# A change to a kernel

A Trainium2 kernel in Tile. Each change is traced through the code before it is run; then its result is given, and at the end why.

## The inputs

From the reference program:

~~~python
kernel_name = 'mk_sandwich_d1_jaxref_r8_0d89ff'
~~~

The reference program's inputs, by name, type and shape:

~~~text
L0_attn_x: float32 [16, 256, 128]
L0_attn_w_qkv: float32 [128, 384]
L0_attn_w_out: float32 [128, 128]
L0_attn_b_out: float32 [128]
L0_ffn_ln1_w: float32 [2, 128]
L0_ffn_ln1_b: float32 [2, 128]
L0_ffn_ln2_w: float32 [2, 128]
L0_ffn_ln2_b: float32 [2, 128]
L0_ffn_wq: float32 [2, 128, 128]
L0_ffn_wk: float32 [2, 128, 128]
L0_ffn_wv: float32 [2, 128, 128]
L0_ffn_wo: float32 [2, 128, 128]
L0_ffn_bq: float32 [2, 128]
L0_ffn_bk: float32 [2, 128]
L0_ffn_bv: float32 [2, 128]
L0_ffn_bo: float32 [2, 128]
L0_ffn_gate_w: float32 [2, 128, 8]
L0_ffn_gate_b: float32 [2, 8]
L0_ffn_e_w1: float32 [2, 8, 128, 512]
L0_ffn_e_b1: float32 [2, 8, 512]
L0_ffn_e_w2: float32 [2, 8, 512, 128]
L0_ffn_e_b2: float32 [2, 8, 128]
~~~

## The kernel

This version passes the check below. Parts that the changes do not touch are left out, as marked.

~~~python
import math
from contextlib import ExitStack
import concourse.bass as bass
import concourse.tile as tile
from concourse import mybir
from concourse.masks import make_identity
from concourse._compat import with_exitstack
F32 = mybir.dt.float32
F32R = mybir.dt.float32r
BF16 = mybir.dt.bfloat16
I32 = mybir.dt.int32
AF = mybir.ActivationFunctionType
ALU = mybir.AluOpType
AX = mybir.AxisListType
PSUM = bass.MemoryType.PSUM
B, T, D = 16, 256, 128
H, HD = 16, 8
L, E, DFF = 2, 8, 512
P = 128
NF = DFF // P
EPS = 1e-5
SCALE = 1.0 / math.sqrt(HD)
NEG = -(2.0 ** 100)
# ... lines 24 to 33 stand in the diff
C_BV = C_BK + 1 + L
NVEC = C_BV + L
R_BOUT, R_BO = 0, D
# ... lines 37 to 46 stand in the diff
def sandwich_kernel(
    ctx: ExitStack,
    tc: tile.TileContext,
    x: bass.AP,
    vecs: bass.AP,
    rows: bass.AP,
    wqk: bass.AP,
    wvo: bass.AP,
    gw: bass.AP,
    w_tok: bass.AP,
    w_seq: bass.AP,
    cuts: bass.AP,
    out: bass.AP,
):
    nc = tc.nc
    const = ctx.enter_context(tc.tile_pool(name="const", bufs=1))
    work = ctx.enter_context(tc.tile_pool(name="work", bufs=2))
    small = ctx.enter_context(tc.tile_pool(name="small", bufs=4))
    ps_s = ctx.enter_context(tc.tile_pool(name="ps_s", bufs=1, space=PSUM))
    ps_a = ctx.enter_context(tc.tile_pool(name="ps_a", bufs=1, space=PSUM))
    ps_m = ctx.enter_context(tc.tile_pool(name="ps_m", bufs=2, space=PSUM))
    dram = ctx.enter_context(tc.tile_pool(name="dram", bufs=1, space=bass.MemoryType.DRAM))
    z = [const.tile([P, 2, D], F32, name=f"z_{b}") for b in range(B)]
    hT2 = [const.tile([P, 2 * T], F32, name=f"hT2_{g}") for g in range(B // 2)]
# ... lines 71 to 81 stand in the diff
        nc.sync.dma_start(t, x[b].rearrange("(i p) d -> p i d", p=P))
        return t
    x0 = {b: load_x(b, "x0", 6) for b in range(2)}
    wqk_sb = const.tile([P, 3, 2, P], F32, name="wqk_sb")
    wvo_sb = const.tile([P, 3, 2, D], F32, name="wvo_sb")
    vec = const.tile([P, NVEC], F32, name="vec")
    row = const.tile([P, NROW], F32, name="row")
    gw_sb = const.tile([P, L, E], F32, name="gw_sb")
    nc.scalar.dma_start(wqk_sb[:, 0], wqk[0])
    cuts_sb = work.tile([4, 2, T], F32, tag="pT", name="cuts_sb", bufs=4)
    nc.scalar.dma_start(cuts_sb, cuts)
    nc.scalar.dma_start(vec, vecs)
    ident = const.tile([P, P], F32, name="ident")
    make_identity(nc, ident)
    nhalf = const.tile([P, 4], F32, name="nhalf")
    nc.gpsimd.memset(nhalf, -0.5)
    masks = [const.tile([P, 4, 64], BF16, name=name) for name in ("mask_q", "mask_k")]
    def make_mask(m):
        full = work.tile([P, 4, P], BF16, tag="an", name=f"full_{m}")
        nc.gpsimd.memset(full, 0.0)
        way = 1 - 2 * m
# ... lines 103 to 138 left out
    before = const.tile([P, P], F32, name="before")
    euler = const.tile([P, 1], F32, name="euler")
    zeros = work.tile([P, 4 * D], F32, tag="w1", name="zeros", bufs=3)
# ... lines 142 to 178 left out
    def stats(mv, src, tag):
        for i in range(mv.shape[1]):
            st = small.tile([P, 6], F32, tag="st", name=f"st_{tag}_{i}")
            nc.vector.bn_stats(st, src[:, i])
            nc.vector.bn_aggr(mv[:, i], st)
    def rsqrt_of(mv, tag):
        n = mv.shape[1]
        rs = small.tile([P, n], F32, tag=f"rs{n}", name=f"rs_{tag}")
        root(rs, mv)
        return rs
    def root(rs, mv):
        nc.gpsimd.tensor_scalar(rs, mv[:, :, 1], EPS, None, ALU.add)
        nc.gpsimd.tensor_tensor(rs, rs, nhalf[:, 0 : mv.shape[1]], ALU.pow)
    def scaled(eng, dst, src, mv, rs):
        for i in range(src.shape[1]):
            eng.tensor_scalar(
                dst[:, i], src[:, i], mv[:, i, 0:1], rs[:, i : i + 1], ALU.subtract, ALU.mult
# ... lines 196 to 203 stand in the diff
    TILES = [(None, 0), (0, 0), (0, 2), (None, 4), (0, 4), (0, 6)]
    def ruled(s, m, nj, o):
        for c in range(2):
            for a in range(NA):
                h = slice(64 * a, 64 * a + 64)
                nc.tensor.matmul(
                    s[:, a, :, o + 64 * c : o + 64 * c + 64], pick[h, c], masks[m][h, 0:nj],
                    start=(c == 0), stop=False, skip_group_check=True,
                )
    def scores_max(n, i, mx, tag):
        u, j0 = TILES[n]
# ... lines 215 to 222 stand in the diff
        for j in range(nj):
            for a in range(NA):
                rows_a = slice(64 * a, 64 * a + ROWMAX)
                qs = q[rows_a, j0 + j, 0:P] if u is None else q[rows_a, j0 + j, P:]
                ks = k[rows_a, j0 + j, 0:P] if u is None else k[rows_a, j0 + j]
# ... lines 228 to 230 left out
        nc.vector.tensor_reduce(
            mx[:, 0 if u is None else 1, :, j0 : j0 + nj], s, AX.X, ALU.max
        )
    def scores_exp(n, i, tag, last):
        u, j0 = TILES[n]
        nj = 4 if u is None else 2
        q, k = qk_rows[i % NQ][:, :, 0], qk_rows[i % NQ][:, :, 1]
        sc = ps_s.tile([P, NA, 512], F32, tag=f"s{1 + n % 2 if last else 2}", name=f"s2_{tag}")
        s = sc.rearrange("p a (j q) -> p a j q", j=nj)
        ruled(s, 1, nj, 0)
        for j in range(nj):
            for a in range(NA):
                rows_a = slice(64 * a, 64 * a + ROWMAX + 2)
# ... lines 244 to 251 left out
    def weighted(n, b, p, av, first):
# ... lines 253 to 256 left out
        for j in range(nj):
            for a in range(NA):
# ... lines 259 to 265 left out
                first.add(c)
    LEAD = 10
    NT = len(TILES)
    EARLY, MAIN, LATE = 0, 1, 2
    class Plan:
        def __init__(self):
            self.steps, self.shift = [], 0
        def put(self, slot, fn, phase=LATE):
            self.steps.append((slot + self.shift, phase, len(self.steps), fn))
        def emit(self):
            with tc.manual_schedule():
                for _, _, _, fn in sorted(self.steps, key=lambda s: s[:3]):
                    fn()
    def plan_norm(plan, s, src, dst, tag, eng=None):
        st = {}
        def first():
            st["mv"] = moments(2, tag)
            stats(st["mv"], src(), tag)
        def second():
# ... lines 285 to 291 stand in the diff
        def normed(k):
            if k == 0:
                st["xn"] = work.tile([P, 4, D], F32, tag="xn", name=f"xn_{i}", bufs=1)
            return st["xn"][:, 2 * k : 2 * k + 2]
        def transpose():
            st["pt"] = transposed([st["xn"][:, k] for k in range(4)], f"i{i}")
        def to_hT():
            st["hT"] = work.tile([P, 2 * T], F32, tag="hT", name=f"hT_{i}")
            hT_of(st["hT"], st["pt"])
        def project(w):
            if w == 1:
                st["hl"] = work.tile([P, 4, 2, T], F32, tag="hl", name=f"hl_{i}", bufs=1)
            if i == 0 and w == 0:
                st["pp", w] = ps_a.tile([P, 2, T], F32, tag="a", name=f"pp_{i}_{w}")
            else:
                st["pp", w] = ps_m.tile([P, 2, T], F32, tag="p", name=f"pp_{i}_{w}", bufs=1)
            nc.tensor.matmul(st["pp", w], wqk_sb[:, a, w], st["hT"], start=True, stop=True)
# ... lines 309 to 311 left out
        def high(w):
            nc.scalar.activation(
                st["hl"][:, 2 * w].bitcast(F32R), st["pp", w], AF.Identity, bias=bias(w)
            )
        def low(w):
            nc.vector.scalar_tensor_tensor(
                st["hl"][:, 2 * w + 1], st["pp", w], bias(w), st["hl"][:, 2 * w],
                ALU.add, ALU.subtract,
            )
        def place(k, n):
            q, kk = n // 2, 2 + n % 2
            nc.sync.dma_start(
                qk_rows[(i + k) % NQ][n : P : 8].bitcast(F32),
                st["hl"][:, q : kk + 1 : kk - q, k],
            )
        def values():
            st["pv"] = ps_m.tile([P, 4, D], F32, tag="m", name=f"pv_{i}")
# ... lines 329 to 333 left out
        def to_va():
            v = va[g % NV]
            for r in range(2):
                nc.scalar.copy(
                    v[:, :, 8 * r : 8 * r + 8, 16 * r : 16 * r + 16 : 2],
                    st["pv"][:, :, 64 * r : 64 * r + 64].rearrange("p i (h d) -> p i h d", d=HD),
# ... lines 340 to 348 stand in the diff
                    plan, s0 - 34, lambda k=k: sources(k), lambda k=k: normed(k), f"i{i}_{k}",
                    nc.vector,
# ... lines 351 to 362 stand in the diff
        for n in range(4):
            plan.put(t + n // 2, lambda n=n: place(0, n), (LATE, EARLY)[n // 2])
            plan.put(t + 2 + n // 2, lambda n=n: place(1, n), (LATE, EARLY)[n // 2])
        plan.put(s0 - 2, values)
        plan.put(s0 - 1, to_va, EARLY)
    def plan_sequence(plan, i, a, b, tag, after):
        s0 = NT * i
        st = {}
        first = set()
        def maximum(n):
            if n == 0:
                st["mx"] = small.tile([P, 2, NA, NJ], F32, tag="mx", name=f"mx_{tag}")
            scores_max(n, i, st["mx"], f"{tag}_{n}")
        def transpose_max():
            st["pm"] = ps_m.tile([P, 512], F32, tag="m", name=f"pm_{tag}")
# ... lines 378 to 395 left out
        def evict():
            st["at"] = work.tile([P, 2, T], F32, tag="at", name=f"at_{tag}")
# ... lines 398 to 403 left out
        def inverse():
# ... lines 405 to 408 left out
        def spread():
# ... lines 410 to 415 left out
        def divide():
            nc.gpsimd.tensor_tensor(st["y"], st["y"], st["r"], ALU.mult)
        def project_out():
            po = ps_m.tile([P, 512], F32, tag="m", name=f"po_{tag}")
            for k in range(2):
                nc.tensor.matmul(
                    po[:, k * D : (k + 1) * D], st["y"][:, k * P : (k + 1) * P], wvo_sb[:, a, 1],
                    start=True, stop=True,
                )
            st["po"] = po[:, 0 : 2 * D].rearrange("p (k d) -> p k d", k=2)
        def products(n):
            if n == 0:
                st["av"] = ps_a.tile([P, 2, T], F32, tag="a", name=f"av_{tag}")
            for k in (n, n + 1):
                weighted(k, b, st["p", k], st["av"], first)
        for n in range(NT):
            plan.put(s0 - LEAD + n, lambda n=n: maximum(n), MAIN)
            plan.put(s0 + n, lambda n=n: exps(n), MAIN)
        for n in range(0, NT, 2):
            plan.put(s0 + n + 3, lambda n=n: products(n))
        plan.put(s0 + NT - LEAD, transpose_max)
        plan.put(s0 + NT - LEAD + 1, high_max, EARLY)
# ... lines 438 to 448 stand in the diff
        st = {}
        def stile(k, name, width=1):
            st[name, k] = small.tile(
                [P, n, width], F32, tag=f"{name}{k}_{n}", name=f"{name}{k}_{tag}", bufs=1
            )
            return st[name, k]
        def largest(k):
            src = st["rest", 0] if k else lg
            mk, tmp = stile(k, "mk"), stile(k, "tmp", E)
            nc.vector.tensor_reduce(mk, src, AX.X, ALU.max)
            nc.vector.tensor_tensor(tmp, src, mk.to_broadcast([P, n, E]), ALU.is_equal)
            nc.vector.tensor_tensor(tmp, tmp, io, ALU.mult)
        def place(k):
            nc.vector.tensor_reduce(pos[:, :, k : k + 1], st["tmp", k], AX.X, ALU.min)
            nc.vector.tensor_tensor(
                oh[k], io, pos[:, :, k : k + 1].to_broadcast([P, n, E]), ALU.is_equal
            )
            if k == 0:
                rest = stile(0, "rest", E)
                nc.vector.scalar_tensor_tensor(rest, oh[0], -BIG, lg, ALU.mult, ALU.add)
# ... lines 469 to 480 left out
    def attention_0(plan):
        def after(plan, s, b, po):
            st = {}
            def bias():
                st["x"] = load_x(b, "xr", 2)
                st["ao"] = work.tile([P, 2, D], F32, tag="ao", name=f"ao_{b}")
                bo = row[:, R_BOUT : R_BOUT + D].unsqueeze(1).to_broadcast([P, 2, D])
                nc.vector.tensor_tensor(st["ao"], po(), bo, ALU.add)
            def an():
                st["an"] = work.tile([P, 2, D], F32, tag="an", name=f"an_{b}")
                return st["an"]
            def residual():
                nc.gpsimd.tensor_tensor(st["an"], st["x"], st["an"], ALU.add)
                nc.sync.dma_start(x1_dram[b], st["an"])
            plan.put(s, bias)
            plan_norm(plan, s + 1, lambda: st["ao"], an, f"a{b}")
            plan.put(s + 3, residual)
            plan_norm(plan, s + 4, lambda: st["an"], lambda: z[b], f"z{b}")
        for g in range(B // 2):
# ... lines 500 to 502 left out
            for b in (2 * g, 2 * g + 1):
                if b + 4 < B:
                    def load(b=b):
                        x0[b + 4] = load_x(b + 4, "x0", 6)
                    plan.put(NT * 2 * g - 26 + 2 * (b % 2), load)
                plan_sequence(plan, b, 0, b, f"0_{b}", after)
    def layer_attention(plan, l, i0, finish):
# ... lines 510 to 520 left out
        first = 18 + 6 * l - plan.shift
# ... lines 522 to 524 left out
        def to_hT(dst, pt):
# ... lines 526 to 529 left out
        def after(plan, s, b, po):
            st = {}
            g, k = divmod(b, 2)
            h = hT2[g][:, k * T : (k + 1) * T]
            def residual():
                nc.vector.tensor_tensor(z[b], z[b], po(), ALU.add)
            def zn():
                st["zn"] = work.tile([P, 2, D], F32, tag="x0", name=f"zn{l}_{b}", bufs=6)
                zns[b] = st["zn"]
                return st["zn"]
            def transpose():
                st["pt"] = transposed([st["zn"][:, k] for k in range(2)], f"c{l}_{b}")
            def affine():
                nc.scalar.activation(
                    h, st["pt"], AF.Identity,
                    bias=vec[:, C_LN2B + l : C_LN2B + l + 1],
                    scale=vec[:, C_LN2W + l : C_LN2W + l + 1], accum_out=hs[:, b : b + 1],
                )
# ... lines 548 to 555 stand in the diff
            def biased(k, g=g):
                zk = z[2 * g + k]
# ... lines 558 to 576 stand in the diff
                zt, st["y"][:, i], w_tok2[:, 2 * b + i // 2, i % 2 : i % 2 + 1], zt,
# ... lines 578 to 585 stand in the diff
            st["pg"] = ps_m.tile([P, 512], F32, tag="m", name=f"pg0_{b}")
            for k in range(2):
                nc.tensor.matmul(
                    st["pg"][:, k * E : (k + 1) * E], h[:, k * P : (k + 1) * P], gw_sb[:, 0],
                    start=True, stop=True,
                )
        def logits():
            gb = row[:, R_GB : R_GB + E].unsqueeze(1).to_broadcast([P, 2, E])
            nc.vector.tensor_tensor(
                lg_tok[:, 2 * b : 2 * b + 2],
                st["pg"][:, 0 : 2 * E].rearrange("p (k e) -> p k e", k=2), gb, ALU.add,
            )
# ... lines 598 to 615 stand in the diff
            return st["pos"]
        steps = top2(lg_tok[:, n], oh, w_tok2[:, n], pos(), f"t{g}")
        def both():
            st["m"] = small.tile([P, 4, E], F32, tag="both", name=f"both_{g}", bufs=2)
            nc.vector.tensor_tensor(st["m"], oh[0], oh[1], ALU.add)
        def rank():
            pr = ps_m.tile([P, 512], F32, tag="m", name=f"pr_{g}")
            st["pr"] = pr[:, 0 : 5 * E].rearrange("p (i e) -> p i e", e=E)
            nc.tensor.matmul(
                st["pr"][:, 0:4], before, st["m"], start=True, stop=False, skip_group_check=True
            )
            for i in range(4):
                nc.tensor.matmul(
                    st["pr"][:, i + 1 :], ones,
                    st["m"][:, i : i + 1].to_broadcast([P, 4 - i, E]),
                    start=False, stop=(i == 3), skip_group_check=True,
# ... lines 632 to 725 stand in the diff
        n = (W_2, NW - W_2)[i]
        t = work.tile([P, n], F32, tag=f"w{i}", name=f"w{i}_{tag}", bufs=3)
        nc.sync.dma_start(t, w[bass.ds(e, 1), :, W_2 * i : W_2 * i + n].squeeze(0))
        if i == 0:
            return t[:, 0:DFF], t[:, DFF:n]
        return t[:, 0 : NF * D].rearrange("p (f d) -> p f d", f=NF), t[:, NF * D : n]
    def plan_expert(plan, s, tag, w, number, h_of, done, ahead=5, last=None):
        st = {}
        def first():
# ... lines 735 to 741 stand in the diff
                        p, w1[:, f * P : (f + 1) * P], h_of(), start=True, stop=True
                    )
                for f, p in fs:
                    nc.scalar.activation(st["gs"][:, f], p, AF.Gelu, bias=b1[:, f : f + 1])
        def second():
            po = ps_a.tile([P, 4, D], F32, tag="a", name=f"pe_{tag}")
            st["po"] = po[:, 0:2] if last is None else [po[:, 0:1]]
            if last is not None:
                po2 = ps_m.tile([P, 4, D], F32, tag="p", name=f"pe2_{tag}", bufs=1)
                st["po"].append(po2[:, 0:1])
            for i in range(2):
                for f in range(NF):
                    nc.tensor.matmul(
                        po[:, i] if last is None else st["po"][i][:, 0],
                        st["gs"][:, f, i * P : (i + 1) * P], st["w2"][0][:, f],
                        start=(f == 0), stop=(f == NF - 1),
                    )
        def fetch_first():
            st["e"] = number()
# ... lines 761 to 767 stand in the diff
            plan.put(s + 2, lambda: last(st["w2"][1]))
# ... lines 769 to 795 stand in the diff
                    st["h"], st["pt"], AF.Identity,
                    bias=vec[:, C_LN2B : C_LN2B + 1], scale=vec[:, C_LN2W : C_LN2W + 1],
                )
# ... lines 799 to 809 stand in the diff
    ix_seq = const.tile([1, B, 2], I32, name="ix_seq")
    def finish_seq(plan, s, b, h):
        st = {}
        def spread():
            st["hb"] = work.tile([P, P], F32, tag="hb", name=f"hb_{b}")
            nc.gpsimd.tensor_scalar(st["hb"], ones, hs[:, b : b + 1], 1.0 / T, ALU.mult, ALU.mult)
        def gate():
            st["pg"] = ps_m.tile([P, 512], F32, tag="m", name=f"pg1_{b}")
            nc.tensor.matmul(st["pg"][:, 0:E], st["hb"], gw_sb[:, 1], start=True, stop=True)
        def logits():
            nc.vector.tensor_tensor(
                lg_seq[:, b], st["pg"][:, 0:E], row[:, R_GB + E : R_GB + 2 * E], ALU.add
            )
        plan.put(s, spread)
        plan.put(s + 6, gate)
        plan.put(s + 7, logits, EARLY)
        if b % 2:
            n = slice(b - 1, b + 1)
            oh = [
                small.tile([P, 2, E], F32, tag=f"oh{k}", name=f"oh{k}_{b}", bufs=1) for k in range(2)
            ]
            steps = top2(lg_seq[:, n], oh, we[:, n], pos_seq[:, n], f"s{b}")
# ... lines 832 to 835 left out
    def plan_seq(plan, s):
        for b in range(B):
            g, i = divmod(b, 2)
            out_st = {}
            def unit(b, k):
                tag = f"s{b}_{k}"
                def number():
# ... lines 843 to 875 left out
                end = u == 2 * B - 1
                plan_expert(
                    plan, s + 2 * u, tag, w_seq, number, lambda: h, halves if end else done,
                    21 if u < 3 else 5, bias if end else None,
# ... lines 880 to 882 left out
            def load(b=b, st=out_st):
                st["x"] = work.tile([P, 2, D], F32, tag="xr", name=f"x1_{b}", bufs=2)
                nc.sync.dma_start(st["x"], x1_dram[b])
            def o_of(b=b, st=out_st):
                st["o"] = work.tile([P, 2, D], F32, tag="an", name=f"o_{b}")
                return st["o"]
            def store(b=b, st=out_st):
                nc.gpsimd.tensor_tensor(st["o"], st["o"], st["x"], ALU.add)
                nc.gpsimd.dma_start(out[b].rearrange("(i p) d -> p i d", p=P), st["o"])
            t = s + 4 * b + 6
            plan.put(t - 4, load)
            if b < B - 1:
                plan_norm(plan, t, lambda b=b: z[b], o_of, f"o{b}")
                plan.put(t + 1, store)
# ... lines 897 to 916 stand in the diff
def kernel(**inputs):
    import numpy as np
    import concourse.bacc as bacc
    from concourse.bass_utils import run_bass_kernel_spmd
    a = {k.removeprefix("L0_"): np.asarray(v) for k, v in inputs.items()}
# ... lines 922 to 924 left out
    wq = np.stack([w_qkv[:, 0:D], *ffn("wq")])
    wk = np.stack([w_qkv[:, D : 2 * D], *ffn("wk")])
    wv = np.stack([w_qkv[:, 2 * D :], *ffn("wv")])
    wo = np.stack([a["attn_w_out"], *ffn("wo")])
    qk_order = np.arange(D).reshape(NA, NJ, HD).transpose(0, 2, 1).ravel()
    v_order = np.arange(D).reshape(NA, 2, 4, HD).transpose(1, 0, 2, 3).ravel()
    o_order = np.arange(D).reshape(NA, 2, 2, 2, HD).transpose(0, 3, 1, 4, 2).ravel()
    zero = np.zeros((1, D), np.float32)
    bq = np.concatenate([zero, ffn("bq")])[:, qk_order]
    bk = np.concatenate([zero, ffn("bk")])[:, qk_order]
    bv = ffn("bv")[:, o_order]
    b1 = ffn("e_b1").reshape(L, E, NF, P)
    vecs = np.concatenate(
        [ffn("ln1_w").T, ffn("ln1_b").T, ffn("ln2_w").T, ffn("ln2_b").T, bq.T, bk.T, bv.T], 1,
    )
# ... lines 940 to 946 stand in the diff
    experts = np.concatenate([ffn("e_w1"), b1.transpose(0, 1, 3, 2), w2, b2], 3)
    half = np.arange(T).reshape(1, T) // 64 - 2 * np.arange(2).reshape(2, 1)
    cuts = np.stack([half == 0, np.where(half == 1, NEG, 0.0)], 1).astype(np.float32)
    maxima = np.broadcast_to(np.array([0.0, -1.0], np.float32)[:, None], (2, 2, T))
    cuts = np.concatenate([cuts, maxima])
    arrays = {
        "x": a["attn_x"],
        "vecs": vecs,
        "rows": rows,
        "wqk": np.stack([wq[:, :, qk_order], wk[:, :, qk_order]], 2),
        "wvo": np.stack([wv[:, :, v_order], wo[:, o_order]], 2),
# ... lines 958 to 963 left out
    ins, args = {}, []
    for name, v in arrays.items():
        v = np.ascontiguousarray(v)
        ins[f"in_{name}"] = v
        args.append(
            nc.dram_tensor(f"in_{name}", v.shape, mybir.dt.from_np(v.dtype), kind="ExternalInput").ap()
        )
    args.append(nc.dram_tensor("out_0", (B, T, D), F32, kind="ExternalOutput").ap())
# ... lines 972 to 975 left out
~~~

## The check

Each version is built for the chip and then run in the instruction-level simulator with its race detector on. The run must end, and the outputs must be finite and agree with the reference within bounds. A version can fail by a data race, a semaphore race, a deadlock, NaN or inf, wrong values, a read of memory that it has not written, or a refusal by the build. The simulator fills memory that was never written with NaN and refuses most reads of bytes that still belong to an earlier tile. Tile gives a tile its slot at its first write; tiles of one tag take their slots in the order in which the code first writes them, while other ready work may be reordered; a deadlock over slots is found when the kernel is built. The race detector takes semaphore waits and drains, with what follows from them, as order. Queue order serves between TensorE's matmuls and transposes, except in the row-tile case below; on another engine it does not order a compute instruction's write after an earlier compute instruction's read, whatever the distance. It also counts as data races, when nothing orders them, two engines on one PSUM bank and 32-partition quadrant, reads included; two matmuls from different row tiles of one tiling mode into one bank and quadrant; and two Pool instructions in which different Q7 cores both read or both write the same 16 partitions, the cores being counted from each operand's start partition. A wait on an engine's compute instruction covers its earlier compute instructions. Most reads of SBUF or PSUM bytes last written under another tensor's name are refused, padding included.

## Change 1, to the kernel above

~~~diff
--- before.py
+++ after.py
@@ -24,10 +24,14 @@
 BIG = 3.0e38
 NA, NJ = 2, 8
 ROWMAX, ROWCUT = 62, 60
-TR, NG = 256, 2
-BG = B // NG
-NB = BG * T // TR
-NTILE = 2 * BG * T // TR + E - 1
+TR = 256
+BA = 10
+NB = B * T // TR
+NTILE = 2 * B * T // TR + E - 1
+NA_T = -(-(2 * BA * T - E * (TR - 1)) // TR)
+NB_T = (2 * BA * T + E * (TR - 1)) // TR - NA_T
+TILES_OF = (NA_T, NTILE - NA_T)
+BLOCKS = E * NB + 8
 C_LN1W, C_LN1B, C_LN2W, C_LN2B = 0, L, 2 * L, 3 * L
 C_BQ = 4 * L
 C_BK = C_BQ + 1 + L
@@ -37,10 +41,14 @@
 R_GB = R_BO + L * D
 R_IOTA = R_GB + L * E
 R_BASE = R_IOTA + E
+NS = 2 * E + 1
 R_STEP = R_BASE + E
 R_LESS = R_STEP + NB
-R_TILE = R_LESS + E * E
-NROW = R_TILE + NTILE
+R_SEG = R_LESS + NS * (NS - 1)
+R_BLOCK = R_SEG + NS
+R_EXP = R_BLOCK + NS
+R_TILE = R_EXP + NS
+NROW = R_TILE + max(TILES_OF)
 W_2 = DFF + NF
 NW = W_2 + DFF + D
 @with_exitstack
@@ -71,11 +79,10 @@
     lg_tok = const.tile([P, 2 * B, E], F32, name="lg_tok")
     lg_seq = const.tile([P, B, E], F32, name="lg_seq")
     hs = const.tile([P, B], F32, name="hs")
-    oh_tok = const.tile([P, 2, 2 * B, E], F32, name="oh_tok")
     w_tok2 = const.tile([P, 2 * B, 2], F32, name="w_tok2")
-    at_tok = const.tile([P, 2 * B, 2], F32, name="at_tok")
-    x_rows = [dram.tile([E * NB * TR, D], F32, name=f"x_rows{q}") for q in range(NG)]
-    y_rows = [dram.tile([NTILE * TR, D], F32, name=f"y_rows{q}") for q in range(NG)]
+    ix_tok = const.tile([P, 2 * B, 2], I32, name="ix_tok")
+    x_rows = dram.tile([BLOCKS * TR, D], F32, name="x_rows")
+    y_rows = dram.tile([BLOCKS * TR, D], F32, name="y_rows")
     x1_dram = [dram.tile([P, 2, D], F32, name=f"x1_{b}") for b in range(B)]
     def load_x(b, tag, bufs):
         t = work.tile([P, 2, D], F32, tag=tag, name=f"{tag}_{b}", bufs=bufs)
@@ -196,8 +203,8 @@
             )
     def moments(n, tag):
         return small.tile([P, n, 2], F32, tag=f"mv{n}", name=f"mv_{tag}")
-    def transposed(srcs, tag):
-        pt = ps_m.tile([P, 4, P], F32, tag="m", name=f"pt_{tag}")
+    def transposed(srcs, tag, bank="m"):
+        pt = ps_m.tile([P, 4, P], F32, tag=bank, name=f"pt_{tag}", bufs=2 if bank == "m" else 1)
         for i, src in enumerate(srcs):
             nc.tensor.transpose(pt[:, i], src, ident)
         return pt[:, 0 : len(srcs)].rearrange("p i t -> p (i t)")
@@ -215,8 +222,9 @@
         nj = 4 if u is None else 2
         q, k = qk_rows[i % NQ][:, :, 0], qk_rows[i % NQ][:, :, 1]
         slot = NT * i - LEAD + n
+        free = slot < 0 or 2 * B * NT - 4 <= slot < 2 * B * NT
         sc = ps_s.tile(
-            [P, NA, 512], F32, tag=f"s{2 - slot % 2 if slot < 0 else 1}", name=f"s1_{tag}"
+            [P, NA, 512], F32, tag=f"s{2 - slot % 2 if free else 1}", name=f"s1_{tag}"
         )
         s = sc.rearrange("p a (j k) -> p a j k", j=nj)
         ruled(s, 0, nj, 0 if u is None else P)
@@ -285,7 +293,7 @@
             rs = rsqrt_of(st["mv"], tag)
             scaled(eng or nc.gpsimd, dst(), src(), st["mv"], rs)
         plan.put(s, first)
-        plan.put(s + 1, second)
+        plan.put(s + 1, second, MAIN if eng else LATE)
     def plan_pair(plan, i, a, sources, applied, hT_of, done=None):
         s0, g = NT * i, i // 2
         st = {}
@@ -340,9 +348,13 @@
                 )
         for k in range(2):
             if i:
+                t = {
+                    4: k - 26, 2 * B: 2 * k - 22, 2 * B + 2: 4 * k - 26, 2 * B + 4: 4 * k - 29,
+                    2 * B + 6: 4 * k - 32,
+                }.get(i, 6 * k - 34)
                 plan_norm(
-                    plan, s0 - 34 + 6 * k if i != 4 else k - 2, lambda k=k: sources(k),
-                    lambda k=k: normed(k), f"i{i}_{k}",
+                    plan, s0 + t, lambda k=k: sources(k), lambda k=k: normed(k), f"i{i}_{k}",
+                    nc.vector if i in (2 * B, 2 * B + 2) else None,
                 )
             else:
                 plan_norm(
@@ -351,12 +363,14 @@
                 )
             if applied:
                 plan.put(s0 - 19 + 6 * k, lambda k=k: applied(k))
-        plan.put(s0 - 22, transpose)
-        plan.put(s0 - 21, to_hT, EARLY)
-        plan.put(s0 - 20, lambda: project(1))
-        plan.put(s0 - 19, lambda: high(1), EARLY)
-        plan.put(s0 - 19, lambda: low(1))
-        t = s0 - {2: 17}.get(i, 15)
+        t = s0 - {2 * B: 18, 2 * B + 2: 20}.get(i, 22)
+        plan.put(t, transpose)
+        plan.put(t + 1, to_hT, EARLY)
+        t = s0 - {2 * B: 17, 2 * B + 2: 19}.get(i, 20)
+        plan.put(t, lambda: project(1))
+        plan.put(t + 1, lambda: high(1), EARLY)
+        plan.put(t + 1, lambda: low(1))
+        t = s0 - {2: 17, 2 * B: 14}.get(i, 15)
         plan.put(s0 - 19 if i == 0 else t - 1, lambda: project(0), LATE if i else EARLY)
         plan.put(t, lambda: high(0), EARLY)
         plan.put(t, lambda: low(0))
@@ -438,11 +452,12 @@
         plan.put(s0 + NT - LEAD + 1, low_max, EARLY)
         plan.put(s0 + 8, evict, EARLY)
         plan.put(s0 + 8, compact, EARLY)
-        plan.put(s0 + 10, inverse)
-        plan.put(s0 + 13, spread)
-        plan.put(s0 + 16, divide)
-        plan.put(s0 + 18, project_out)
-        after(plan, s0 + 18, b, lambda: st["po"])
+        t = [s0 + k for k in ((9, 11, 14, 15) if i == 2 * B - 1 else (10, 13, 16, 18))]
+        plan.put(t[0], inverse)
+        plan.put(t[1], spread)
+        plan.put(t[2], divide)
+        plan.put(t[3], project_out)
+        after(plan, t[3], b, lambda: st["po"])
     def top2(lg, oh, w, pos, tag):
         n = lg.shape[1]
         io = row[:, R_IOTA : R_IOTA + E].unsqueeze(1).to_broadcast([P, n, E])
@@ -548,8 +563,9 @@
             plan.put(s, residual)
             plan_norm(plan, s + 1, lambda: z[b], zn, f"c{l}_{b}")
             plan.put(s + 4, transpose)
-            plan.put(s + 6, affine, EARLY)
-            finish(plan, s + 6, b, h)
+            t = s + (5 if l == 0 and b == B - 1 else 6)
+            plan.put(t, affine, EARLY)
+            finish(plan, t, b, h)
         for g in range(B // 2):
             def source(k, g=g):
                 return z[2 * g + k]
@@ -558,19 +574,32 @@
                 nc.gpsimd.tensor_tensor(zk, zk, bo.unsqueeze(1).to_broadcast([P, 2, D]), ALU.add)
             if l == 1:
                 for k in range(2):
-                    plan_combine(plan, NT * (i0 + 2 * g) - 44 + 6 * k, 2 * g + k)
+                    t = NT * (i0 + 2 * g)
+                    if g == 0:
+                        plan_combine(plan, t - 26 + 2 * k, k, 2, [t - 23 + 2 * k] * 2)
+                    elif g == 1:
+                        plan_combine(
+                            plan, t - 32 + 4 * k, 2 + k, 1, [t - 27 + 4 * k, t - 26 + 4 * k]
+                        )
+                    else:
+                        t += 4 * k - (36, 40)[g - 2] if g < 4 else 6 * k - 44
+                        plan_combine(plan, t, 2 * g + k, 1, [t + 6, t + 7])
             plan_pair(plan, i0 + 2 * g, 1 + l, source, biased, to_hT)
             for b in (2 * g, 2 * g + 1):
                 plan_sequence(plan, i0 + b, 1 + l, b, f"{1 + l}_{b}", after)
-    def plan_combine(plan, s, b):
+    def plan_combine(plan, s, b, pace, adds):
         st = {}
         def gather(i):
             if i == 0:
                 st["y"] = work.tile([P, 4, D], F32, tag="yg", name=f"yg_{b}")
-            nc.gpsimd.indirect_dma_start(
-                st["y"][:, i], None, y_rows[b // BG],
-                bass.IndirectOffsetOnAxis(ap=ix_y[:, 2 * b + i // 2, i % 2 : i % 2 + 1], axis=0),
-            )
+            get = nc.gpsimd.indirect_dma_start(
+                st["y"][:, i], None, y_rows,
+                bass.IndirectOffsetOnAxis(ap=ix_tok[:, 2 * b + i // 2, i % 2 : i % 2 + 1], axis=0),
+            ).ins
+            if i == 0 and b in (0, BA):
+                for store in stores[: NA_T + NB_T] if b == 0 else stores[NA_T + NB_T :]:
+                    tc.add_manual_dep(get, store.name, SYNC)
+            apart_from(get, "y")
         def add(i):
             zt = z[b][:, i // 2]
             nc.vector.scalar_tensor_tensor(
@@ -578,8 +607,8 @@
                 ALU.mult, ALU.add,
             )
         for i in range(4):
-            plan.put(s + i, lambda i=i: gather(i))
-            plan.put(s + 6 + i // 2, lambda i=i: add(i))
+            plan.put(s + i // pace, lambda i=i: gather(i))
+            plan.put(adds[i // 2], lambda i=i: add(i))
     def finish_tok(plan, s, b, h):
         st = {}
         def gate():
@@ -598,18 +627,31 @@
         plan.put(s, gate)
         plan.put(s + 1, logits, EARLY)
         if b % 2:
-            plan_rows(plan, s + 4, b // 2)
+            plan_rows(plan, s + (1 if b == B - 1 else 4), b // 2)
     base = row[:, R_BASE : R_BASE + E]
-    taken = [base] * NG
+    taken = [base]
+    S_A = 2 * B * NT + 4
+    S_B = S_A + 2 * NA_T + 2
     zns = {}
-    puts = [[] for _ in range(NG)]
+    puts, stores, seen = [], [], [0]
     apart = const.tile([1, 1], F32, name="apart")
-    ix_y = const.tile([P, 2 * B, 2], I32, name="ix_y")
-    ix_tile = [const.tile([1, NTILE, 2], I32, name=f"ix_tile{q}") for q in range(NG)]
+    SYNC = mybir.DependencyInfo(mybir.DependencyClass.Sync, mybir.DependencyReason.DATA)
+    ix_tile = [const.tile([1, n, 2], I32, name=f"ix_tile{q}") for q, n in enumerate(TILES_OF)]
+    run = const.tile([1, 2, E], F32, name="run")
+    scratch = const.tile([1, 160], F32, name="scratch")
+    wide = const.tile([1, max(TILES_OF) * NS], F32, name="wide")
+    def apart_from(ins, group):
+        tc.declare_no_dep(ins, group=group, reason="distinct rows")
+        tc.add_to_no_dep_group(group, ins)
+        nc.gpsimd.memset(apart, 0.0)
     def plan_rows(plan, s, g):
         n = slice(4 * g, 4 * g + 4)
-        oh = [oh_tok[:, k, n] for k in range(2)]
-        q = 2 * g // BG
+        oh = [
+            small.tile([P, 4, E], F32, tag=f"oht{k}", name=f"oht{k}_{g}", bufs=2) for k in range(2)
+        ]
+        q = 0 if 2 * g < BA else 1
+        last = 2 * g + 2 in (BA, B)
+        pace = 2 if 2 * g + 2 in (BA, B - 2, B) else 1
         st = {}
         def pos():
             st["pos"] = small.tile([P, 4, 2], F32, tag="pos4", name=f"pos_{g}")
@@ -632,94 +674,118 @@
                 )
         def address():
             rk = small.tile([P, 4, E], F32, tag="rk", name=f"rk_{g}", bufs=1)
-            old = taken[q]
+            old = taken[-1]
             nc.vector.tensor_tensor(
                 rk, st["pr"][:, 0:4], old.unsqueeze(1).to_broadcast([P, 4, E]), ALU.add
             )
-            taken[q] = small.tile([P, E], F32, tag="taken", name=f"taken_{g}", bufs=2)
-            nc.vector.tensor_tensor(taken[q], st["pr"][:, 4], old, ALU.add)
+            taken.append(small.tile([P, E], F32, tag="taken", name=f"taken_{g}", bufs=2))
+            nc.vector.tensor_tensor(taken[-1], st["pr"][:, 4], old, ALU.add)
             tmp = small.tile([P, 4, E], F32, tag="rk_oh", name=f"rk_oh_{g}", bufs=1)
+            at = small.tile([P, 4, 2], F32, tag="at_tok", name=f"at_tok_{g}", bufs=1)
             for k in range(2):
                 nc.vector.tensor_tensor(tmp, rk, oh[k], ALU.mult)
-                nc.vector.tensor_reduce(at_tok[:, n, k : k + 1], tmp, AX.X, ALU.add)
-            st["ix"] = small.tile([P, 4, 2], I32, tag="ix", name=f"ix_{g}", bufs=2)
-            nc.vector.tensor_copy(st["ix"], at_tok[:, n])
+                nc.vector.tensor_reduce(at[:, :, k : k + 1], tmp, AX.X, ALU.add)
+            nc.vector.tensor_copy(ix_tok[:, n], at)
         def scatter(i, k):
             put = nc.gpsimd.indirect_dma_start(
-                x_rows[q],
-                bass.IndirectOffsetOnAxis(ap=st["ix"][:, i, k : k + 1], axis=0),
+                x_rows,
+                bass.IndirectOffsetOnAxis(ap=ix_tok[:, 4 * g + i, k : k + 1], axis=0),
                 zns[2 * g + i // 2][:, i % 2], None,
             ).ins
-            tc.declare_no_dep(put, group=f"rows{q}", reason="distinct rows")
-            tc.add_to_no_dep_group(f"rows{q}", put)
-            puts[q].append(put)
-            nc.gpsimd.memset(apart, 0.0)
+            puts.append(put)
+            apart_from(put, "x")
         for i, fn in enumerate(steps):
-            plan.put(s + i, fn)
-        plan.put(s + 5, both)
-        plan.put(s + 6, rank)
-        plan.put(s + 7, address)
+            plan.put(s + i // pace, fn)
+        t = s + 5 // pace
+        plan.put(t, both)
+        plan.put(t + 1, rank)
+        plan.put(t + 2, address)
         for i in range(8):
-            plan.put(s + 9 + i, lambda i=i: scatter(i // 2, i % 2))
-        if 2 * g + 2 == BG * (q + 1):
-            if q + 1 < NG:
-                plan_table(plan, s + 8, q, 2)
-            else:
-                plan_table(plan, s + 8, q, 8)
+            at = t + 5 - pace + i // pace if q == 0 else S_A + 9 + (8 * g - 4 * BA + i) // 2
+            plan.put(at, lambda i=i: scatter(i // 2, i % 2))
+        if last:
+            plan_table(plan, t + 3, q, (3, 6)[q])
     def plan_table(plan, s, q, pace):
         st = {}
-        def small_op(shape, name, fn):
-            def step():
-                st[name] = small.tile(shape, F32, tag=name, name=f"{name}{q}", bufs=1)
-                fn(st[name])
-            steps.append(step)
-        def again(fn):
-            steps.append(fn)
         V = nc.vector
-        table = [1, NTILE, E]
-        number = row[0:1, R_TILE : R_TILE + NTILE]
         steps = []
-        small_op([P, E], "count", lambda t: V.tensor_tensor(t, taken[q], base, ALU.subtract))
-        small_op([P, E, NB], "over", lambda t: V.tensor_tensor(
-            t, st["count"].unsqueeze(2).to_broadcast([P, E, NB]),
-            row[:, R_STEP : R_STEP + NB].unsqueeze(1).to_broadcast([P, E, NB]), ALU.is_gt))
-        small_op([P, E], "tiles", lambda t: V.tensor_reduce(t, st["over"], AX.X, ALU.add))
-        small_op([P, E, E], "less", lambda t: V.tensor_tensor(
-            t, st["tiles"].unsqueeze(1).to_broadcast([P, E, E]),
-            row[:, R_LESS : R_LESS + E * E].rearrange("p (e f) -> p e f", f=E), ALU.mult))
-        small_op([P, E], "first", lambda t: V.tensor_reduce(t, st["less"], AX.X, ALU.add))
-        small_op([P, E], "end", lambda t: V.tensor_tensor(t, st["first"], st["tiles"], ALU.add))
-        small_op([P, E], "way", lambda t: V.scalar_tensor_tensor(
-            t, st["first"], float(TR), base, ALU.mult, ALU.subtract))
-        small_op(table, "past", lambda t: V.tensor_tensor(
-            t, st["end"][0:1].unsqueeze(1).to_broadcast(table),
-            number.unsqueeze(2).to_broadcast(table), ALU.is_le))
-        small_op([1, NTILE, 1], "mine", lambda t: V.tensor_reduce(t, st["past"], AX.X, ALU.add))
-        again(lambda: V.tensor_scalar(st["mine"], st["mine"], float(E - 1), None, ALU.min))
-        small_op([1, NTILE, 1], "shown", lambda t: V.tensor_scalar(
-            t, st["mine"], -float(E), None, ALU.add))
-        again(lambda: V.tensor_tensor(
-            st["past"], row[0:1, R_IOTA : R_IOTA + E].unsqueeze(1).to_broadcast(table),
-            st["shown"].to_broadcast(table), ALU.is_equal))
-        again(lambda: V.tensor_tensor(
-            st["past"], st["past"], st["way"][0:1].unsqueeze(1).to_broadcast(table), ALU.mult))
-        small_op([1, NTILE, 1], "block", lambda t: V.tensor_reduce(
-            t, st["past"], AX.X, ALU.add))
-        again(lambda: V.scalar_tensor_tensor(
-            st["block"][:, :, 0], st["block"][:, :, 0], -1.0 / TR, number, ALU.mult, ALU.add))
-        again(lambda: V.tensor_scalar(
-            st["block"], st["block"], float(E * NB - 1), None, ALU.min))
-        again(lambda: V.tensor_copy(ix_tile[q][:, :, 0:1], st["mine"]))
-        again(lambda: V.tensor_copy(ix_tile[q][:, :, 1:2], st["block"]))
-        n = slice(2 * BG * q, 2 * BG * (q + 1))
-        shape = [P, 2 * BG, E]
-        for k in range(2):
-            small_op(shape, "step", lambda t, k=k: V.tensor_tensor(
-                t, oh_tok[:, k, n], st["way"].unsqueeze(1).to_broadcast(shape), ALU.mult))
-            small_op([P, 2 * BG, 1], "to", lambda t: V.tensor_reduce(
-                t, st["step"], AX.X, ALU.add))
-            again(lambda k=k: V.tensor_tensor(
-                ix_y[:, n, k : k + 1], at_tok[:, n, k : k + 1], st["to"], ALU.add))
+        at = [0]
+        def new(name, *shape):
+            n = math.prod(shape)
+            t = scratch[0:1, at[0] : at[0] + n]
+            at[0] += n
+            st[name] = t.rearrange("p (a b) -> p a b", b=shape[1]) if len(shape) > 1 else t
+            return st[name]
+        def broad(n, m):
+            return wide[0:1, 0 : n * m].rearrange("p (a b) -> p a b", b=m)
+        def const_row(o, n):
+            return row[0:1, o : o + n]
+        ns = E if q == 0 else 2 * E
+        nt = TILES_OF[q]
+        count = new("count", E)
+        steps.append(lambda: V.tensor_tensor(count, taken[-1][0:1], base[0:1], ALU.subtract))
+        def blocks(name):
+            t = new(name, E, 1)
+            over = broad(E, NB)
+            steps.append(lambda: V.tensor_tensor(
+                over, count.unsqueeze(2).to_broadcast([1, E, NB]),
+                const_row(R_STEP, NB).unsqueeze(1).to_broadcast([1, E, NB]), ALU.is_gt))
+            steps.append(lambda: V.tensor_reduce(t, over, AX.X, ALU.add))
+            return t[:, :, 0]
+        size, start = new("size", ns), new("start", ns + 1)
+        if q == 0:
+            held = blocks("held")
+            steps.append(lambda: V.tensor_copy(run[:, 1], held))
+            steps.append(lambda: V.tensor_scalar(count, count, 1.0 - TR, None, ALU.add))
+            full = blocks("full")
+            steps.append(lambda: V.tensor_copy(size, full))
+            steps.append(lambda: V.tensor_copy(start, const_row(R_BLOCK, ns + 1)))
+        else:
+            held = blocks("held")
+            steps.append(lambda: V.tensor_tensor(size[:, 0:E], run[:, 1], run[:, 0], ALU.subtract))
+            steps.append(lambda: V.tensor_tensor(size[:, E:], held, run[:, 1], ALU.subtract))
+            steps.append(lambda: V.tensor_copy(start, const_row(R_BLOCK, ns + 1)))
+            steps.append(lambda: V.tensor_tensor(
+                start[:, 0:ns], start[:, 0:ns], run.rearrange("p a e -> p (a e)"), ALU.add))
+        less = broad(ns + 1, ns)
+        first = new("first", ns + 1, 1)
+        of_less = const_row(R_LESS, NS * (NS - 1)).rearrange("p (a b) -> p a b", b=NS - 1)
+        steps.append(lambda: V.tensor_tensor(
+            less, size.unsqueeze(1).to_broadcast([1, ns + 1, ns]), of_less[:, 0 : ns + 1, 0:ns],
+            ALU.mult))
+        steps.append(lambda: V.tensor_reduce(first, less, AX.X, ALU.add))
+        steps.append(lambda: V.tensor_tensor(start, start, first[:, :, 0], ALU.subtract))
+        if q == 0:
+            steps.append(lambda: V.tensor_scalar(
+                run[:, 0], first[:, 0:E, 0], -1.0, float(nt), ALU.mult, ALU.add))
+            steps.append(lambda: V.tensor_scalar(run[:, 0], run[:, 0], 0.0, None, ALU.max))
+            steps.append(lambda: V.tensor_tensor(run[:, 0], run[:, 0], size, ALU.min))
+        past, hot = broad(nt, ns), broad(nt, ns + 1)
+        mine, block = new("mine", nt, 1), new("block", nt, 1)
+        number = const_row(R_TILE, nt)
+        steps.append(lambda: V.tensor_tensor(
+            past, first[:, 1:, 0].unsqueeze(1).to_broadcast([1, nt, ns]),
+            number.unsqueeze(2).to_broadcast([1, nt, ns]), ALU.is_le))
+        steps.append(lambda: V.tensor_reduce(mine, past, AX.X, ALU.add))
+        for o, dst in ((None, block), (R_EXP, None)):
+            def ones_at():
+                V.tensor_tensor(
+                    hot, const_row(R_SEG, ns + 1).unsqueeze(1).to_broadcast([1, nt, ns + 1]),
+                    mine.to_broadcast([1, nt, ns + 1]), ALU.is_equal)
+            def times(o=o):
+                V.tensor_tensor(
+                    hot, hot, (start if o is None else const_row(o, ns + 1)).unsqueeze(1)
+                    .to_broadcast([1, nt, ns + 1]), ALU.mult)
+            steps.append(ones_at)
+            steps.append(times)
+            if o is None:
+                steps.append(lambda: V.tensor_reduce(block, hot, AX.X, ALU.add))
+                steps.append(lambda: V.tensor_tensor(
+                    block[:, :, 0], block[:, :, 0], number, ALU.add))
+                steps.append(lambda: V.tensor_copy(ix_tile[q][:, :, 1:2], block))
+            else:
+                steps.append(lambda: V.tensor_reduce(block, hot, AX.X, ALU.add))
+                steps.append(lambda: V.tensor_copy(ix_tile[q][:, :, 0:1], block))
         for i, fn in enumerate(steps):
             plan.put(s + i // pace, fn)
     def expert(w, e, i, tag):
@@ -735,7 +801,7 @@
             w1, b1 = st["w1"]
             st["gs"] = work.tile([P, NF, T], F32, tag="pT", name=f"gs_{tag}", bufs=4)
             for f2 in range(NF // 2):
-                ph = ps_s.tile([P, 2, 512], F32, tag=f"s{1 + f2}", name=f"ph_{tag}_{f2}")
+                ph = ps_s.tile([P, 2, 512], F32, tag=f"s{2 - f2}", name=f"ph_{tag}_{f2}")
                 fs = [(2 * f2 + i, ph[:, i, 0:T]) for i in range(2)]
                 for f, p in fs:
                     nc.tensor.matmul(
@@ -761,7 +827,7 @@
             st["w1"] = expert(w, st["e"], 0, tag)
         def fetch_second():
             st["w2"] = expert(w, st["e"], 1, tag)
-        plan.put(s - ahead, fetch_first)
+        plan.put(s - ahead, fetch_first, MAIN)
         plan.put(s - ahead + 2, fetch_second)
         plan.put(s + 1, first, MAIN)
         if last is not None:
@@ -769,27 +835,38 @@
         plan.put(s + 3, second)
         plan.put(s + 3, lambda: done(st["po"], st["w2"][1]))
     def plan_tokens(plan, s, q):
-        x_blocks = x_rows[q].rearrange("(c i p) d -> c p i d", i=2, p=P)
-        y_blocks = y_rows[q].rearrange("(c i p) d -> c p i d", i=2, p=P)
+        x_blocks = x_rows.rearrange("(c i p) d -> c p i d", i=2, p=P)
+        y_blocks = y_rows.rearrange("(c i p) d -> c p i d", i=2, p=P)
+        spare = {}
+        def room(m):
+            if m == 2:
+                parts = work.tile([P, 8, 2, D], F32, tag="hl", name="x_hl", bufs=1)
+                spare.update({2 + i: parts[:, i] for i in range(8)})
+            if m == 12:
+                spare[m] = work.tile([P, 4, D], F32, tag="xn", name="x_xn", bufs=1)[:, 0:2]
+            return spare.get(m)
         def unit(m):
             tag = f"t{q}_{m}"
             st = {}
             def fetch():
-                e = nc.sync.value_load(ix_tile[q][0:1, m, 0:1], min_val=0, max_val=E - 1)
-                c = nc.sync.value_load(ix_tile[q][0:1, m, 1:2], min_val=0, max_val=E * NB - 1)
-                st["xt"] = work.tile([P, 2, D], F32, tag="xr", name=f"xt_{tag}", bufs=2)
-                load = nc.sync.dma_start(st["xt"], x_blocks[bass.ds(c, 1)].squeeze(0)).ins
-                if m == 0:
-                    for put in puts[q]:
-                        tc.add_manual_dep(
-                            load, put.name,
-                            mybir.DependencyInfo(
-                                mybir.DependencyClass.Sync, mybir.DependencyReason.DATA
-                            ),
-                        )
-                return e
+                if q:
+                    load()
+                return nc.sync.value_load(ix_tile[q][0:1, m, 0:1], min_val=0, max_val=E - 1)
+            def load():
+                c = nc.sync.value_load(ix_tile[q][0:1, m, 1:2], min_val=0, max_val=BLOCKS - 1)
+                st["xt"] = room(m) if q == 0 else None
+                if st["xt"] is None:
+                    st["xt"] = work.tile([P, 2, D], F32, tag="xr", name=f"xt_{tag}", bufs=2)
+                get = nc.sync.dma_start(st["xt"], x_blocks[bass.ds(c, 1)].squeeze(0)).ins
+                for put in puts[seen[0] :]:
+                    tc.add_manual_dep(get, put.name, SYNC)
+                seen[0] = len(puts)
+            if q == 0:
+                plan.put(s - 5 + (2 * m if m < 2 else m + 1), load, MAIN)
             def turn():
-                st["pt"] = transposed([st["xt"][:, i] for i in range(2)], tag)
+                st["pt"] = transposed(
+                    [st["xt"][:, i] for i in range(2)], tag, "p" if q == 0 or m < NB_T else "m"
+                )
             def affine():
                 st["h"] = work.tile([P, T], F32, tag="r", name=f"ht_{tag}")
                 nc.scalar.activation(
@@ -799,11 +876,16 @@
             def done(po, b2):
                 y = work.tile([P, 2, D], F32, tag="ao", name=f"y_{tag}")
                 nc.vector.tensor_tensor(y, po, b2.unsqueeze(1).to_broadcast([P, 2, D]), ALU.add)
-                nc.gpsimd.dma_start(y_blocks[m], y)
+                c = nc.gpsimd.value_load(
+                    ix_tile[q][0:1, m, 1:2], min_val=0, max_val=BLOCKS - 1
+                )
+                store = nc.gpsimd.dma_start(y_blocks[bass.ds(c, 1)].squeeze(0), y).ins
+                stores.append(store)
+                apart_from(store, "y")
             plan_expert(plan, s + 2 * m, tag, w_tok, fetch, lambda: st["h"], done)
             plan.put(s + 2 * m - 1, turn, MAIN)
             plan.put(s + 2 * m, affine, EARLY)
-        for m in range(NTILE):
+        for m in range(TILES_OF[q]):
             unit(m)
     we = const.tile([P, B, 2], F32, name="we")
     pos_seq = const.tile([P, B, 2], F32, name="pos_seq")
@@ -897,20 +979,17 @@
     plan = Plan()
     start_steps(plan)
     attention_0(plan)
-    n = 0
-    for q in range(NG):
-        fill = x_rows[q].rearrange("(c p r) d -> c p r d", p=P, r=8)
-        for c in range(fill.shape[0]):
-            plan.put(4 * n, lambda fill=fill, c=c: nc.sync.dma_start(
-                fill[c].rearrange("p (u r) d -> p u (r d)", u=2),
-                zeros.unsqueeze(1).to_broadcast([P, 2, 4 * D]),
-            ))
-            n += 1
+    fill = [t.rearrange("(c p r) d -> c p r d", p=P, r=8) for t in (x_rows, y_rows)]
+    n = fill[0].shape[0]
+    for c in range(2 * n):
+        plan.put(8 * c // 3, lambda c=c: nc.sync.dma_start(
+            fill[c // n][c % n].rearrange("p (u r) d -> p u (r d)", u=2),
+            zeros.unsqueeze(1).to_broadcast([P, 2, 4 * D]),
+        ))
     layer_attention(plan, 0, B, finish_tok)
-    S_TOK = 2 * B * NT + 2
-    plan_tokens(plan, S_TOK, 0)
-    plan_tokens(plan, S_TOK + 2 * NTILE, 1)
-    plan.shift = 4 * NTILE + 4
+    plan_tokens(plan, S_A, 0)
+    plan_tokens(plan, S_B, 1)
+    plan.shift = S_B + 2 * NB_T + 28 - 2 * B * NT
     layer_attention(plan, 1, 2 * B, finish_seq)
     plan_seq(plan, 3 * B * NT + 1)
     plan.emit()
@@ -940,7 +1019,9 @@
     rows = np.concatenate(
         [a["attn_b_out"], ffn("bo").ravel(), ffn("gate_b").ravel(),
          np.arange(E) - E, np.arange(E) * (NB * TR), np.arange(NB) * TR,
-         (np.arange(E)[None] < np.arange(E)[:, None]).ravel(), np.arange(NTILE)]
+         (np.arange(NS - 1)[None] < np.arange(NS)[:, None]).ravel(), np.arange(NS),
+         np.append(np.tile(np.arange(E), 2), E) * NB, np.append(np.tile(np.arange(E), 2), 0),
+         np.arange(max(TILES_OF))]
     ).astype(np.float32)
     w2 = ffn("e_w2").reshape(L, E, NF, P, D).transpose(0, 1, 3, 2, 4).reshape(L, E, P, NF * D)
     b2 = np.broadcast_to(ffn("e_b2")[:, :, None], (L, E, P, D))
~~~

### Trace

1. Hunks in order.
- Constants: TR=256, BA=10, NB=16, NTILE=39, BLOCKS=136. NA_T=ceil((5120−2040)/256)=13. NB_T=7160//256−13=14. TILES_OF=(13,26). NS=17; `row` grows.
- `oh_tok`, `at_tok`, `ix_y` go; `ix_tok` comes; single `x_rows`, `y_rows` of 136 blocks.
- `transposed` gains PSUM tag "p"; `scores_max` alternates s1/s2 at slots 188..191.
- `plan_pair`, `plan_sequence`, `after`: slots retimed; `plan_norm`: `second` gets MAIN if `eng` is passed.
- `plan_combine`: gathers by `ix_tok`, manual deps on `stores`, group "y".
- `plan_rows`: tags `oht`, one `taken` chain, q=1 scatters delayed.
- `plan_table`: rewritten over `scratch`, `wide`, `run`.
- `plan_expert`: s-tags swapped, `fetch_first` MAIN.
- `plan_tokens`: `room`, `load`, dynamic stores.
- Fills cover both DRAM tiles; S_A=196, S_B=224, shift=224+28+28−192=88. Host rows extended.

2. Counts. Can group A always supply 13 full blocks? Its 5120 rows leave at most 2040 in partial blocks, so full ≥ ceil(3080/256)=13. Held blocks ≤ 27, so the remainder is ≤14=NB_T; these segments come first in table 1. Total held ≤ 39=13+26. An expert holds at most 4096 rows, 16 blocks. All agree.

3. Table space. `scratch` at q=1: count 8, size 16, start 17, held 8, first 17, mine 26, block 26 = 118 ≤ 160. At q=0: 8+8+9+8+8+9+13+13=76. `wide` holds 26·17=442; `hot` needs 442, `less` 272, `over` 128. `less`, `past`, `hot` alias, and each is reduced before the next overwrite, all within one tile.

4. Table 0 values. `count>j·256` summed gives held. After adding −255, the test is count ≥ (j+1)·256, giving full. `start` reads 9 entries of R_BLOCK: 0,16,…,112,0. The ninth would be used only for mine=8, which needs a tile number ≥ total full ≥ 13; numbers stop at 12. `run[:,0]`=min(max(13−first,0),size) is the number of blocks done. All operands sit on partition 0.

5. Table 1. Sizes are held_A−done and held−held_A; `start` adds `run` flattened (done, held_A), matching. Is a partial A block processed before B rows land? Step 8 answers. Idle tiles have mine=16, expert 0, block 128+number−total. Total ≥ 32−13=19, so the block ≤ 128+6=134 < 136, zero-filled. Blocks are distinct, which justifies group "y" among stores.

6. `taken[-1]` at table 0. For g=4, b=9: i=25, s0=150, `after` at 168, finish 174, rows s=178, pace 2, t=180, `address` 182, table from 183. For g=5: s0=162, rows s=190, pace 1, t=195, `address` 197. The count step at 183 reads g=4's tile. About 26 steps at pace 3 end near 191; the first `load` is at 196−5=191 MAIN. Exact count: 1+2+1+1+2+1+1=9, +3=12, +3=15, +2=17, +5=22, +4=26; indices 24,25 land at 183+8=191 LATE. Index 21 (the block copy) is at 190, before `load(0)`.

7. Index 25 is `V.tensor_copy(ix_tile[q][:, :, 0:1], block)`, the expert column, at slot 191, phase LATE by default. Who reads it first? `plan_expert(plan, s + 2 * m, ...)` puts `fetch_first` at `s - ahead` = 196−5 = 191, now with MAIN. Sorting is by (slot, phase), and MAIN=1 precedes LATE=2. So `fetch` for m=0 runs `value_load(ix_tile[0][0:1, 0, 0:1])` in trace order before the copy that writes it. The step count needs confirming.

8. Recount of q=0. 0 count; 1,2 held; 3 run1; 4 count shift; 5,6 full; 7 size; 8 start; 9 less; 10 first; 11 start subtract; 12,13,14 run0; 15 past; 16 mine; 17 ones_at; 18 times; 19 reduce; 20 add; 21 copy block; 22 ones_at; 23 times; 24 reduce; 25 copy expert. 25//3=8. The base slot: `plan_table(plan, t + 3, ...)` with t=s+5//2=s+2. The s of rows: `after(plan, t[3])` with t[3]=s0+18, affine t=s+6, `finish(plan, t)`, `plan_rows(plan, s+4)`. s0=NT·(i0+b)=6·25=150 → 168 → 174 → 178 → t=180 → 183. The shift is 0 during these puts. The slot 191 stands. In sorted order the read comes first, and no earlier instruction writes column 0 of `ix_tile0`. On B rows: scatters for q=1 start at 205, group A loads run at 191, 193, then 194..204 (m+1+191, m=2..12), all MAIN, so A's loads precede them.

9. Is NT=6? `TILES` has six entries. Does the passing version agree with this arithmetic? There g=3 (b=7): s0=138, rows s=166, table at 174, far ahead of 189. For q=1 there: b=15, s0=186, rows 214, table 222, 24 steps at pace 8 end at 224; tokens at 194+46=240, fetch 235. No conflict, and no evidence against step 8. The calls `plan_sequence(plan, i0 + b, ...)` and `layer_attention(plan, 0, B, finish_tok)` are printed, so i=16+9=25 holds.

10. Consequence. The load reads bytes 0..3 of `ix_tile0`, while only the interleaved column 1 was written (slot 190). Tile orders the later copy after this read, so there is no race; the value is NaN fill taken as int32, outside 0..7, and then indexes `w[bass.ds(e, 1)]`. That is an unwritten read, followed by an out-of-bounds address or a failed range check. The Trainium skill does not say how a register load of unwritten SBUF is reported.

11. Table 1 timing. g=7: s0=186, t[3]=201, affine 206, rows s=207, t=209, `address` 211, table 212, 21 steps at pace 6, last index 20 at 215. First fetch at 219. Closed. `run[:,0]` was written at 187.

12. Tag "x0" (bufs 6) holds `zn` for b=10..15 until the delayed scatters: six tiles. `zn9` is scattered at 185..186, and `zn15` is written near 203. Scatters for g=5 run 205..208, g=6 209..212, g=7 213..216, after `address` 211. Sufficient, provided layer 1's first `zn` comes much later, which the shift of 88 gives.

13. B loads. `load` at 219 depends on `puts[seen[0]:]`, all 24 B scatters traced by 216. Later loads receive no manual edge and rely on the Sync queue having waited. B scatters against A's loads of `x_rows`: `declare_no_dep` covers group "x" only. The same pattern of first-load deps is printed for q=0 at 191, after the g=4 scatters at 183..186.

14. Gathers. b=0 at slot 192−26+88=254. Store m of q=1 is at 227+2m; m=13 gives 253, so `stores[:27]` exists. b=10: t=252+0−44=208, +88=296; the last store is at 277. Stores after 254 touch B-only blocks or idle blocks, disjoint from A rows. Gathers and stores share group "y", so whole-tensor dynamic ranges depend on the detector resolving actual addresses; this is a possible race.

15. `room`: "hl" reshaped as [P,8,2,D] is 8 KiB, equal to [P,4,2,T]. It is written from 194 and read until m=9's turn at 213; layer 1's `project(1)` is at 192−17+88=263. "xr" serves m=0,1,10,11: m=10 loads at 202 after turns 195, 197. No cycle.

16. Weighing. The printed slots put the expert `value_load` for tile 0 at (191, MAIN) and its producer at (191, LATE), on every schedule. This precedes the possible race of step 14. The forecast is a read of unwritten memory; a build refusal or hang is less likely.

Verdict before the run: it reads memory that it has not written, or goes out of bounds (chance of passing: 17 in 100).

### Result

The version read memory that it had not written, or went out of bounds.

~~~text
RuntimeError: Attempt to read data for sbuf tensor ix_tile0_159 (id: 59) accessed memory that's uninitialized
~~~

## Trying a fix

Steps 7 and 8 found this fault: `ix_tile0_159` in the message is `ix_tile[0]`, whose expert column is copied at (191, LATE) after `fetch_first` has read it at (191, MAIN). The repair must put that copy first. Phase EARLY for the steps of `plan_table` does so and leaves every slot unchanged.

~~~diff
--- before.py
+++ after.py
@@ -788,5 +788,5 @@
                 steps.append(lambda: V.tensor_copy(ix_tile[q][:, :, 0:1], block))
         for i, fn in enumerate(steps):
-            plan.put(s + i // pace, fn)
+            plan.put(s + i // pace, fn, EARLY)
     def expert(w, e, i, tag):
         n = (W_2, NW - W_2)[i]
~~~

The copy moves to (191, EARLY), before the fetch. The table's steps keep their mutual order, and both tables still start one slot after their `address`, at 183 after 182 and at 212 after 211. No tile or space is added. What remains is what the early stop hid: dynamic stores against gathers in group "y", the reused "hl" and "xn" tiles, and the long shift; the counts recounted for these agree, so passing is likelier than not. Chance of passing: 72 in 100.

The patched version passed the check.

The pass confirms that the copy in slot 191 came too late for the fetch, and that none of the hidden faults the forecast feared stops the check; the patched version was not run on a chip. The patch cures the order. It gives up only the place of the table steps, now ahead of MAIN and LATE steps of their slots. Table 1 needed no mending: its last step is at 215, its first fetch at 219.

## Why change 1 failed

The deciding rule comes from the code: `Plan.emit` traces steps sorted by slot, then phase, then insertion order, and in straight code, as here, the dependencies that Tile itself adds order a read only after writes that are traced before it. In the kernel before the change the table ran from 174 to 185 and the first fetch stood at 189; that margin protected the load.

A chip would be harmed too: tile 0 would take its expert number for `w[bass.ds(e, 1)]` from stale SBUF bytes (not run).

The trace in hindsight. Steps 7 and 8 decided it, and both hold.

Step 10 left open how the unwritten value would show; the message shows that the simulator refuses the read itself, which settles that doubt. Step 13 relied on the Sync queue's first wait for the later loads. That holds, since the issuing queue waits before its first load and issues the later ones after it. Step 14's possible race between gathers and stores in group "y" is ruled out by counts of steps 2 and 14. The blocks with A rows number at most 27, and they are stored by the first 27 stores. The first gather of `b == 0` waits for those stores in the Pool queue, ahead of the other gathers. The later stores write other blocks, and the gather of `b == BA` waits for them.

To carry over. When a change retimes steps in a plan sorted by slot and phase, or moves a step to an earlier phase, compute the slot and phase of the write that each first reader needs and of that reader, here the expert copy and the first `value_load`. On equal slots the phase decides which is traced first, and on equal phases the order of the `put` calls.
